# A first attention layer, then six local-attention and gated feed-forward layers

A Trainium2 kernel in raw Bass, and a series of changes to it. Each change is traced through the code, then its result is given.

The kernel runs attention over 16 sequences of 256 tokens, first with a small plain layer, then in `DEPTH` layers of windowed attention and gated feed-forward. In attention each sequence takes one slot of eight steps on PE, ACT, DVE and Pool. A slot handles the eight score quads of the current sequence and, between them, the projection items of the next one, as listed in `DEEP_STEPS` or `FIRST_STEPS`. Items pass through three PSUM work banks in turn, while `b.sq`, `b.m1`, `b.m2` and `b.rot` hold squares, products and rotated heads. Counting semaphores order all of this: PE raises `work_full`, ACT `work_read`, DVE `work_free`, Pool `rotated`, and the waits on them are computed from an item's place in the order or from its number.

## The inputs

The reference program's inputs, by name, type and shape:

~~~text
L0_attn_x: float32 [16, 256, 128]
L0_attn_w_qkv: float32 [384, 128]
L0_attn_b_qkv: float32 [384]
L0_attn_w_proj: float32 [128, 128]
L0_attn_b_proj: float32 [128]
L0_ffn_Wqkv: float32 [6, 128, 3072]
L0_ffn_q_scale: float32 [6, 64]
L0_ffn_k_scale: float32 [6, 64]
L0_ffn_Wo: float32 [6, 1024, 128]
L0_ffn_ln_g: float32 [6, 128]
L0_ffn_ln_b: float32 [6, 128]
L0_ffn_W1: float32 [6, 128, 682]
L0_ffn_b1: float32 [6, 682]
L0_ffn_W2: float32 [6, 341, 128]
L0_ffn_b2: float32 [6, 128]
~~~

## The kernel

This version passes the check below. Parts that the changes do not touch are left out, as marked.

~~~python
from contextlib import ExitStack
import numpy as np
import concourse.bass as bass
from concourse import mybir
ALU = mybir.AluOpType
ACT = mybir.ActivationFunctionType
F32 = mybir.dt.float32
BF16 = mybir.dt.bfloat16
I32 = mybir.dt.int32
AX_X = mybir.AxisListType.X
P = 128
SEQS, N_TOK, DIM = 16, 256, 128
TOKENS = SEQS * N_TOK
DEPTH = 6
HEADS, DIM_HEAD = 16, 64
INNER = HEADS * DIM_HEAD
DIM_INNER = int(DIM * 4 * 2 / 3)
HEAD_DIM0 = DIM // HEADS
SCALE0 = HEAD_DIM0 ** -0.5
QK_SCALE = 8.0
WINDOW = 32
BLOCK_Q = 64
BLOCK_K = BLOCK_Q + WINDOW
BLOCKS = N_TOK // BLOCK_Q
PADDED = N_TOK + WINDOW
QUADS = 8
UNIT = 512
UNITS = TOKENS // UNIT
LN_EPS = 1e-5
RSQRT_MAGIC = 1597463007.0
NEWTON_OPS = 11
FIRST_N = 2
F_CHUNKS = [(c * P, min(P, DIM_INNER - c * P)) for c in range(-(-DIM_INNER // P))]
NF = len(F_CHUNKS)
DEEP_STEPS = [
    ([("PJ", 0)], [("PJ", 1)], []),
    ([("PJ", 2)], [("PJ", 3)], []),
    ([("PJ", 4)], [("PJ", 5)], [("V", 0)]),
    ([("PJ", 6)], [("PJ", 7)], [("V", 1)]),
    ([("TQ", 0)], [("V", 2)], [("V", 3)]),
    ([("TQ", 1)], [("TK", 0)], [("V", 4)]),
    ([("TK", 1), ("TQ", 2)], [("TQ", 3)], [("V", 5), ("V", 6)]),
    ([("TK", 2)], [("TK", 3)], [("V", 7)]),
]
FIRST_STEPS = [
    ([("Q", 0)], [], []), ([("K", 0)], [], []), ([], [], [("V0", 0)]), ([], [], [("V0", 1)]),
    ([], [], [("V0", 2)]), ([], [], [("V0", 3)]), ([], [], []), ([], [], []),
]
STEPS = QUADS
PT_LAG, PV_LAG = 2, 3
PROJECT_STEP = 3
INPUT_STEP = 4
DRAIN = PROJECT_STEP + 1
class Geometry:
    def __init__(self, first):
        self.first = first
        self.steps = FIRST_STEPS if first else DEEP_STEPS
        order = [item for step in self.steps for place in step for item in place]
        assert len(order) % 3 == 0
        self.order = order
        self.index = {item: j for j, item in enumerate(order)}
        self.act_index = {item: j for j, item in enumerate(i for i in order if i[0] != "V0")}
        self.dve_index = {item: j for j, item in enumerate(i for i in order if i[0] not in ("V", "Q", "K"))}
        self.acts, self.dves = len(self.act_index), len(self.dve_index)
        self.items = len(order)
        self.quads_per_out = 4 if first else 2
        self.outs = QUADS // self.quads_per_out
# ... lines 68 to 71 left out
def counts(e, n, pers):
    if isinstance(n, int):
        c = {per: n * per for per in pers}
    else:
        c = {per: (e.snap(n * per) if per > 1 else n) for per in pers}
    return c, {per: v - per for per, v in c.items()}, {per: v + per for per, v in c.items()}
def bf16_parts_matmul(e, out, stat, moving, start, stop, skip=False):
    (sh, sl), (mh, ml) = stat, moving
    e.matmul(out, sh, mh, start=start, stop=False, skip_group_check=skip)
    e.matmul(out, sh, ml, start=False, stop=False, skip_group_check=skip)
    return e.matmul(out, sl, mh, start=False, stop=stop, skip_group_check=skip)
def rsqrt_op(e, i, x, y, a, src, floor, scale):
    if i == 0:
        return e.tensor_scalar(x, src, floor, scale, ALU.max, ALU.mult)
    if i == 1:
        return e.tensor_scalar(y.bitcast(I32), x.bitcast(I32), -0.5, RSQRT_MAGIC, ALU.mult, ALU.add)
    if i % 3 == 2:
        return e.tensor_tensor(a, y, y, ALU.mult)
    if i % 3 == 0:
        return e.scalar_tensor_tensor(a, a, -0.5, x, ALU.mult, ALU.mult)
    return e.scalar_tensor_tensor(y, a, 1.5, y, ALU.add, ALU.mult)
def quad_heads(g, m):
    t, quad = divmod(m, 4)
    if g.first:
        return t, 32 * quad, 32, [(r, 4 * quad + r) for r in range(4)]
    half, odd = divmod(quad, 2)
    return t, 64 * odd, 64, [(4 * half + j, 8 * half + 2 * j + odd) for j in range(4)]
class AttentionSems:
    def __init__(self, ctx, nc, tag):
        def sem(name):
            return ctx.enter_context(nc.semaphore(f"{tag}_{name}"))
# ... lines 103 to 123 left out
def pe_credit(e, g, s):
    e.sem_inc(s.work_full, FIRST_N * g.items)
    e.sem_inc(s.scores, FIRST_N * 8)
    e.sem_inc(s.pt_full, FIRST_N * 8)
    e.sem_inc(s.pv_full, FIRST_N * 8)
    e.sem_inc(s.proj_full, FIRST_N)
def act_credit(e, g, s):
    e.sem_inc(s.x_hi, FIRST_N * 2)
    e.sem_inc(s.work_read, FIRST_N * g.acts)
    e.sem_inc(s.exps, FIRST_N * 8)
    e.sem_inc(s.pt_copied, FIRST_N * 8)
    e.sem_inc(s.out_hi, FIRST_N * g.outs)
# ... lines 136 to 144 left out
def pool_credit(e, g, s):
    e.sem_inc(s.rotated, FIRST_N * 8)
    e.sem_inc(s.k_scaled, FIRST_N * 4)
    e.sem_inc(s.probs, FIRST_N * 8)
def pe_item(e, g, s, b, item, c, nxt):
    kind, u = item
    j = g.index[item]
    bank = b.work[j % 3]
    before = g.order[j - 3]
    if before in g.dve_index:
        e.wait_ge(s.work_free, c[g.dves] + g.dve_index[before] + 1 - (g.dves if j < 3 else 0))
    else:
        e.wait_ge(s.work_read, c[g.acts] + g.act_index[before] + 1 - (g.acts if j < 3 else 0))
    if kind == "PJ":
        isq, t, half = u // 4, (u % 4) // 2, u % 2
        col = (0 if isq else INNER) + 512 * half
        tok = slice(g.lead + P * t, g.lead + P * (t + 1))
        for k, (xp, wp) in enumerate([(b.xh, b.wh), (b.xh, b.wl), (b.xl, b.wh)]):
            mm = e.matmul(bank[:, :], xp[:, nxt, tok], wp[:, col:col + 512], start=(k == 0), stop=(k == 2))
    elif kind == "V":
        blk, half = divmod(u, 2)
        col = 2 * INNER + 512 * half
        tok = slice(BLOCK_Q * blk, BLOCK_Q * blk + BLOCK_K)
        for k, (xp, wp) in enumerate([(b.xh, b.wh), (b.xh, b.wl), (b.xl, b.wh)]):
            mm = e.matmul(bank[0:BLOCK_K, :], xp[:, nxt, tok], wp[:, col:col + 512], start=(k == 0), stop=(k == 2))
    elif kind in ("TQ", "TK"):
        if kind == "TQ":
            e.wait_ge(s.rotated, c[8] + 4 + u + 1)
            src = b.rot[:, 4 + u, :]
        else:
            e.wait_ge(s.k_scaled, c[4] + u + 1)
            src = b.rot[:, u, :]
        for p in range(4):
            mm = e.transpose(bank[:, P * p:P * (p + 1)], src[:, P * p:P * (p + 1)], b.ident[:, :])
    elif kind in ("Q", "K"):
        col = 0 if kind == "Q" else DIM
        tok = slice(g.lead, g.lead + N_TOK)
        mm = e.matmul(bank[:, 0:N_TOK], b.w0[:, col:col + P], b.x0[:, nxt, tok], start=True, stop=True)
    else:
        tok = slice(BLOCK_Q * u, BLOCK_Q * u + BLOCK_K)
        mm = e.matmul(bank[0:BLOCK_K, 0:DIM], b.x0[:, nxt, tok], b.w0[:, 2 * DIM:3 * DIM], start=True, stop=True)
    mm.then_inc(s.work_full, 1)
def pe_scores(e, g, s, b, m, c, par):
    t, row, rows, heads = quad_heads(g, m)
    bank = b.scores[m % 2]
    e.wait_ge(s.exps, c[8] + m - 1)
    if m == 0 and g.first:
        e.wait_ge(s.work_read, c[g.acts] + g.acts)
    elif m == 0:
        e.wait_ge(s.work_free, c[g.dves] + g.dve_index[("TK", 1)] + 1)
    elif m == 4 and not g.first:
        e.wait_ge(s.work_free, c[g.dves] + g.dves)
    mask = b.maskb[:, b.mask_of(g, t), :].unsqueeze(1).broadcast_to([P, 4, BLOCK_K])
    e.matmul(bank[:, 0:4 * BLOCK_K].rearrange("p (h k) -> p h k", h=4), b.identb[:, :], mask,
             start=True, stop=False, skip_group_check=True)
    r = slice(row, row + rows)
    for k in range(2):
        blk = 2 * t + k
        for j, (slot, _) in enumerate(heads):
            qs = slice(P * t + BLOCK_Q * k, P * t + BLOCK_Q * (k + 1))
            ks = slice(BLOCK_Q * blk, BLOCK_Q * blk + BLOCK_K)
            out = bank[64 * k:64 * k + 64, BLOCK_K * j:BLOCK_K * (j + 1)]
            stop = k == 1 and j == 3
            if g.first:
                last = e.matmul(out, b.q0[r, par, slot, qs], b.k0[r, par, ks], start=False, stop=stop, skip_group_check=True)
            else:
                last = bf16_parts_matmul(e, out, (b.qh[r, par, slot, qs], b.ql[r, par, slot, qs]),
                                         (b.kh[r, par, slot, ks], b.kl[r, par, slot, ks]), False, stop, skip=True)
    last.then_inc(s.scores, 1)
def pe_transpose_probs(e, g, s, b, m, c):
    e.wait_ge(s.probs, c[8] + m + 1)
    e.wait_ge(s.pt_copied, c[8] + m - 1)
    if m == 2:
        e.wait_ge(s.residual, c[1] + 0)
    for j in range(4):
        mm = e.transpose(b.pt[m % 2][0:BLOCK_K, P * j:P * (j + 1)], b.probs[:, m % 4, j, :], b.ident[:, :])
    mm.then_inc(s.pt_full, 1)
def pe_values(e, g, s, b, m, c, par):
# ... lines 223 to 232 left out
    for k in range(2):
        blk = 2 * t + k
        for j, (slot, h) in enumerate(heads):
            probs = b.ptf[:, m % 2, P * j + BLOCK_Q * k:P * j + BLOCK_Q * (k + 1)]
            if g.first:
# ... lines 238 to 240 left out
            else:
                col = P * (slot % 4) + BLOCK_Q * k
                mm = e.matmul(b.out[row:row + 64, col:col + BLOCK_Q],
                              b.v[:, par, blk, DIM_HEAD * h:DIM_HEAD * (h + 1)], probs, start=True, stop=True)
    mm.then_inc(s.pv_full, 1)
def pe_project(e, g, s, b, c):
    out = b.pt[0][:, 0:N_TOK]
    if g.first:
        e.wait_ge(s.out_hi, c[g.outs] + g.outs)
        mm = e.matmul(out, b.wo0[:, :], b.ot[:, :], start=True, stop=True)
    else:
        e.wait_ge(s.out_lo, c[g.outs] + g.outs)
        for p in range(g.chunks):
            mm = bf16_parts_matmul(e, out, (b.woh[:, p, :], b.wol[:, p, :]), (b.oth[:, p, :], b.otl[:, p, :]),
                                   p == 0, p == g.chunks - 1)
    mm.then_inc(s.proj_full, 1)
def lagging(m, lag, c, cp, par, prev, cur):
    if m >= lag:
        return (m - lag, c, par) if cur else None
    return (m - lag + QUADS, cp, 1 - par) if prev else None
def pe_slot(e, g, s, b, n, par, prev, cur, nxt):
    c, cp, cn = counts(e, n, (g.items, g.acts, g.dves, 8, 4, 2, g.outs, 1))
    for m in range(STEPS if cur else DRAIN):
        places = g.steps[m] if nxt else ([], [], [])
        if nxt and m == 0:
            e.wait_ge(s.x_hi if g.first else s.x_lo, cn[2] + 2)
        for item in places[0]:
            pe_item(e, g, s, b, item, cn, 1 - par)
        if cur:
            pe_scores(e, g, s, b, m, c, par)
        quad = lagging(m, PT_LAG, c, cp, par, prev, cur)
        if quad:
            pe_transpose_probs(e, g, s, b, quad[0], quad[1])
        for item in places[1]:
            pe_item(e, g, s, b, item, cn, 1 - par)
        quad = lagging(m, PV_LAG, c, cp, par, prev, cur)
        if quad:
            pe_values(e, g, s, b, *quad)
        if prev and m == PROJECT_STEP:
            pe_project(e, g, s, b, cp)
        for item in places[2]:
            pe_item(e, g, s, b, item, cn, 1 - par)
def pe_first_items(e, g, s, b, n):
    c, _, _ = counts(e, n, (g.items, g.acts, g.dves, 8, 4, 2))
    e.wait_ge(s.x_hi if g.first else s.x_lo, c[2] + 2)
    for step in g.steps:
        for item in step[0] + step[1] + step[2]:
            pe_item(e, g, s, b, item, c, 0)
def act_input(e, g, s, b, n, seq, par):
    c, _, _ = counts(e, n, (g.items, g.acts, g.dves, 2))
    e.wait_ge(s.work_full, c[g.items] - g.items)
    if g.first:
        e.activation(b.x0[:, par, g.lead:g.lead + N_TOK], b.X[:, bass.ds(seq * N_TOK, N_TOK)], ACT.Copy).then_inc(s.x_hi, 2)
# ... lines 294 to 296 left out
def dve_input(e, g, s, b, n, seq, par):
    if g.first:
        return
    c, _, _ = counts(e, n, (2,))
    a = g.lead
    for k, (r, d) in enumerate([(slice(0, 64), 0), (slice(64, P), 1)]):
        e.wait_ge(s.x_hi, c[2] + k + 1)
        e.tensor_tensor(b.xl[r, par, a + d:a + N_TOK], b.X[r, bass.ds(seq * N_TOK, N_TOK - d)],
                        b.xh[r, par, a + d:a + N_TOK], ALU.subtract).then_inc(s.x_lo, 1)
def act_item(e, g, s, b, item, c, nxt):
    kind, u = item
    j = g.index[item]
    bank = b.work[j % 3]
    if kind == "V0":
        return
    e.wait_ge(s.work_full, c[g.items] + j + 1)
    if kind == "PJ":
        if u >= 2:
            e.wait_ge(s.work_free, c[g.dves] + g.dve_index[("PJ", u - 2)] + 1)
        e.activation(b.sq[:, u % 2, :], bank[:, :], ACT.Square).then_inc(s.work_read, 1)
    elif kind == "V":
        blk, half = divmod(u, 2)
        e.activation(b.v[:, nxt, blk, 512 * half:512 * (half + 1)], bank[0:BLOCK_K, :], ACT.Copy).then_inc(s.work_read, 1)
    elif kind in ("TQ", "TK"):
        t, half = divmod(u, 2)
        dst, off = (b.qh, 0) if kind == "TQ" else (b.kh, g.lead)
        e.activation(dst[:, nxt, 4 * half:4 * half + 4, off + P * t:off + P * (t + 1)],
                     bank[:, :].rearrange("p (h t) -> p h t", h=4), ACT.Copy).then_inc(s.work_read, 1)
    elif kind == "Q":
        for r in range(4):
            op = e.activation(b.q0[:, nxt, r, :], bank[:, 0:N_TOK], ACT.Identity, bias=b.qbias[:, r:r + 1],
                              scale=b.rowmask[:, r:r + 1])
        op.then_inc(s.work_read, 1)
    else:
        e.activation(b.k0[:, nxt, g.lead:g.lead + N_TOK], bank[:, 0:N_TOK], ACT.Identity, bias=b.qkb[:, 1:2]).then_inc(s.work_read, 1)
def first_values(v, par, blk):
    flat = v[:, par, blk, 0:4 * (DIM + HEAD_DIM0)].rearrange("p (r x) -> p r x", r=4)
    return flat[:, :, 0:128].rearrange("p r (g y) -> p r g y", g=4)[:, :, :, 0:HEAD_DIM0]
def act_exp(e, g, s, b, m, c, par):
    t, row, rows, heads = quad_heads(g, m)
    if m == 0 and not g.first:
        e.wait_ge(s.newton, c[2 * NEWTON_OPS] + 2 * NEWTON_OPS)
    e.wait_ge(s.neg_max, c[8] + m + 1)
    e.wait_ge(s.pt_full, c[8] + m - 3)
    for j, (_, h) in enumerate(heads):
        scale = SCALE0 if g.first else b.rq[:, par, t * HEADS + h:t * HEADS + h + 1]
        op = e.activation(b.probs[:, m % 4, j, :], b.scores[m % 2][:, BLOCK_K * j:BLOCK_K * (j + 1)], ACT.Exp,
                          bias=b.nmax[:, m % 2, j:j + 1], scale=scale, accum_out=b.den[:, m % 4, j:j + 1])
    op.then_inc(s.exps, 1)
def act_copy_pt(e, g, s, b, m, c):
    e.wait_ge(s.pt_full, c[8] + m + 1)
    e.wait_ge(s.pv_full, c[8] + m - 1)
    e.activation(b.ptf[:, m % 2, :], b.pt[m % 2][0:BLOCK_K, :], ACT.Copy).then_inc(s.pt_copied, 1)
def out_views(g, b, i, part):
    t, half = divmod(i, 2)
    return (part[:, 4 * half:4 * half + 4, P * t:P * (t + 1)],
            b.out[:, :].rearrange("p (h t) -> p h t", h=4))
def act_out_hi(e, g, s, b, i, c):
    e.wait_ge(s.pv_full, c[8] + g.quads_per_out * (i + 1))
    if i == 0:
        e.wait_ge(s.proj_full, c[1] + 0)
    if g.first:
        e.activation(b.ot[:, P * i:P * (i + 1)], b.out[:, 0:P], ACT.Copy).then_inc(s.out_hi, 1)
    else:
        dst, src = out_views(g, b, i, b.oth)
        e.activation(dst, src, ACT.Copy).then_inc(s.out_hi, 1)
def out_number(g, quad):
    return quad // g.quads_per_out if (quad + 1) % g.quads_per_out == 0 else None
def act_slot(e, g, s, b, n, seq, par, prev, cur, nxt, with_input):
    c, cp, cn = counts(e, n, (g.items, g.acts, g.dves, 8, 4, 2, g.outs, 1, 2 * NEWTON_OPS))
    for m in range(STEPS if cur else DRAIN):
        places = g.steps[m] if nxt else ([], [], [])
        for item in places[0]:
            act_item(e, g, s, b, item, cn, 1 - par)
        if cur:
            act_exp(e, g, s, b, m, c, par)
        for item in places[1]:
            act_item(e, g, s, b, item, cn, 1 - par)
        quad = lagging(m, PT_LAG, c, cp, par, prev, cur)
        if quad:
            act_copy_pt(e, g, s, b, quad[0], quad[1])
        quad = lagging(m, PV_LAG, c, cp, par, prev, cur)
        if quad and out_number(g, quad[0]) is not None:
            act_out_hi(e, g, s, b, out_number(g, quad[0]), quad[1])
        for item in places[2]:
            act_item(e, g, s, b, item, cn, 1 - par)
        if with_input and m == INPUT_STEP:
            act_input(e, g, s, b, n + 2, seq + 2, par)
def act_first_items(e, g, s, b, n, seq):
    act_input(e, g, s, b, n, seq, 0)
    act_input(e, g, s, b, n + 1, seq + 1, 1)
    c, _, _ = counts(e, n, (g.items, g.acts, g.dves, 4, 1))
    for step in g.steps:
        for item in step[0] + step[1] + step[2]:
            act_item(e, g, s, b, item, c, 0)
def dve_item(e, g, s, b, item, c, nxt):
    kind, u = item
    j = g.index[item]
    bank = b.work[j % 3]
    if item not in g.dve_index:
        return
    if kind == "V0":
        e.wait_ge(s.work_full, c[g.items] + j + 1)
    else:
        e.wait_ge(s.work_read, c[g.acts] + g.act_index[item] + 1)
    if kind == "PJ":
        isq, t, half = u // 4, (u % 4) // 2, u % 2
        col = (0 if isq else 2 * HEADS) + HEADS * t + 8 * half
        e.tensor_reduce(b.ss[:, nxt, col:col + 8], b.sq[:, u % 2, :].rearrange("p (h d) -> p h d", h=8), AX_X, ALU.add)
        pj = bank[:, :].rearrange("p (h s d) -> p h s d", h=8, s=2)
        first = 0 if isq else 2
        cos = b.table[:, t, first, :].rearrange("p (s d) -> p s d", s=2).unsqueeze(1).broadcast_to([P, 8, 2, 32])
        sin = b.table[:, t, first + 1, :].rearrange("p (s d) -> p s d", s=2).unsqueeze(1).broadcast_to([P, 8, 2, 32])
        e.wait_ge(s.rotated, c[8] + u - 1)
        e.tensor_tensor(b.m1[:, u % 2, :].rearrange("p (h s d) -> p h s d", h=8, s=2), pj, cos, ALU.mult)
        e.tensor_tensor(b.m2[:, u % 2, :].rearrange("p (h s d) -> p h s d", h=8, s=2), pj[:, :, ::-1, :], sin,
                        ALU.mult).then_inc(s.work_free, 1)
    elif kind in ("TQ", "TK"):
        t, half = divmod(u, 2)
        hi, lo, off = (b.qh, b.ql, 0) if kind == "TQ" else (b.kh, b.kl, g.lead)
        where = (slice(None), nxt, slice(4 * half, 4 * half + 4), slice(off + P * t, off + P * (t + 1)))
        e.tensor_tensor(lo[where], bank[:, :].rearrange("p (h t) -> p h t", h=4), hi[where],
                        ALU.subtract).then_inc(s.work_free, 1)
    else:
        e.tensor_tensor(first_values(b.v, nxt, u), bank[0:BLOCK_K, 0:DIM].rearrange("p (g r d) -> p r g d", g=4, r=4),
                        b.vbias[:, :].rearrange("p (g r d) -> p r g d", g=4, r=4), ALU.add).then_inc(s.work_free, 1)
def dve_newton(e, g, s, b, i, c, nxt):
    isq, op = divmod(i, NEWTON_OPS)
    cols = slice(0, 2 * HEADS) if isq else slice(2 * HEADS, 4 * HEADS)
    if op == 0:
        last = g.dve_index[("PJ", 7 if isq else 3)]
        e.wait_ge(s.work_free, c[g.dves] + last + 1)
    e.wait_ge(s.newton, c[2 * NEWTON_OPS] + i)
    x, a = b.nx[:, cols], b.na[:, cols]
    y = b.rq[:, nxt, :] if isq else b.rk[:, :]
    scale = 1.0 / (QK_SCALE * QK_SCALE) if isq else 1.0
    rsqrt_op(e, op, x, y, a, b.ss[:, nxt, cols], 1e-24, scale).then_inc(s.newton, 1)
# ... lines 434 to 443 left out
        e.scalar_tensor_tensor(b.nmax[:, m % 2, :], b.rmax[:, m % 2, :], -1.0, b.rq[:, par, h0:h0 + 7:2],
                               ALU.mult, ALU.mult).then_inc(s.neg_max, 1)
def dve_recip(e, g, s, b, m, c):
    e.wait_ge(s.exps, c[8] + m + 1)
    e.reciprocal(b.rden[:, m % 4, :], b.den[:, m % 4, :]).then_inc(s.recip, 1)
def dve_out_lo(e, g, s, b, i, c):
    e.wait_ge(s.out_hi, c[g.outs] + i + 1)
    dst, src = out_views(g, b, i, b.otl)
    hi, _ = out_views(g, b, i, b.oth)
    e.tensor_tensor(dst, src, hi, ALU.subtract).then_inc(s.out_lo, 1)
def dve_residual(e, g, s, b, c, seq):
    e.wait_ge(s.proj_full, c[1] + 1)
    if g.first:
        x = b.X1[:, bass.ds(seq * N_TOK, N_TOK)]
        e.scalar_tensor_tensor(x, b.pt[0][:, 0:N_TOK], b.qkb[:, 2:3], x, ALU.add, ALU.add).then_inc(s.residual, 1)
    else:
        x = b.X[:, bass.ds(seq * N_TOK, N_TOK)]
        e.tensor_tensor(x, b.pt[0][:, 0:N_TOK], x, ALU.add).then_inc(s.residual, 1)
NEWTON_AT = {2: range(0, 5), 3: range(5, 11), 4: range(11, 16), 5: range(16, 22)}
def dve_slot(e, g, s, b, n, seq, par, prev, cur, nxt, with_input):
    c, cp, cn = counts(e, n, (g.items, g.acts, g.dves, 8, 4, 2, g.outs, 1, 2 * NEWTON_OPS))
    for m in range(STEPS if cur else DRAIN):
        places = g.steps[m] if nxt else ([], [], [])
        newton = list(NEWTON_AT.get(m, ())) if nxt and not g.first else []
        def step_newton():
            if newton:
                dve_newton(e, g, s, b, newton.pop(0), cn, 1 - par)
        if cur:
            dve_max(e, g, s, b, m, c, par)
        step_newton()
        for item in places[0]:
            dve_item(e, g, s, b, item, cn, 1 - par)
        step_newton()
        if cur:
            dve_recip(e, g, s, b, m, c)
        step_newton()
        for item in places[1]:
            dve_item(e, g, s, b, item, cn, 1 - par)
        step_newton()
        quad = lagging(m, PV_LAG, c, cp, par, prev, cur)
        if quad and not g.first and out_number(g, quad[0]) is not None:
            dve_out_lo(e, g, s, b, out_number(g, quad[0]), quad[1])
        step_newton()
        for item in places[2]:
            dve_item(e, g, s, b, item, cn, 1 - par)
        if prev and m == PROJECT_STEP:
            dve_residual(e, g, s, b, cp, seq - 1)
        if with_input and m == INPUT_STEP:
            dve_input(e, g, s, b, n + 2, seq + 2, par)
        while newton:
            step_newton()
def dve_first_items(e, g, s, b, n, seq):
    dve_input(e, g, s, b, n, seq, 0)
    dve_input(e, g, s, b, n + 1, seq + 1, 1)
    c, _, _ = counts(e, n, (g.items, g.acts, g.dves, 8, 4, 2 * NEWTON_OPS))
    for m, step in enumerate(g.steps):
        for item in step[0] + step[1] + step[2]:
            dve_item(e, g, s, b, item, c, 0)
        if not g.first:
            for i in NEWTON_AT.get(m, ()):
                dve_newton(e, g, s, b, i, c, 0)
def pool_rotate(e, g, s, b, u, c):
    e.wait_ge(s.work_free, c[g.dves] + g.dve_index[("PJ", u)] + 1)
    e.wait_ge(s.work_full, c[g.items] + g.index[("TQ", u - 4) if u >= 4 else ("TK", u)] + 1 - g.items)
    e.tensor_tensor(b.rot[:, u, :], b.m1[:, u % 2, :], b.m2[:, u % 2, :], ALU.add).then_inc(s.rotated, 1)
def pool_scale_k(e, g, s, b, u, c):
    if u == 0:
        e.wait_ge(s.newton, c[2 * NEWTON_OPS] + NEWTON_OPS)
        e.wait_ge(s.rotated, c[8] + 4)
    t, half = divmod(u, 2)
    rk = b.rk[:, t * HEADS + 8 * half:t * HEADS + 8 * half + 8].unsqueeze(2).broadcast_to([P, 8, DIM_HEAD])
    v = b.rot[:, u, :].rearrange("p (h d) -> p h d", h=8)
    e.tensor_tensor(v, v, rk, ALU.mult).then_inc(s.k_scaled, 1)
def pool_normalise(e, g, s, b, m, c):
    e.wait_ge(s.recip, c[8] + m + 1)
    p = b.probs[:, m % 4, :, :]
    e.tensor_tensor(p, p, b.rden[:, m % 4, :].unsqueeze(2).broadcast_to([P, 4, BLOCK_K]), ALU.mult).then_inc(s.probs, 1)
SCALE_K_AT = {4: (0,), 5: (1,), 6: (2, 3)}
def pool_items(e, g, s, b, m, c):
    if g.first:
        return
    for u in SCALE_K_AT.get(m, ()):
        pool_scale_k(e, g, s, b, u, c)
    for kind, u in g.steps[m][0] + g.steps[m][1] + g.steps[m][2]:
        if kind == "PJ":
            pool_rotate(e, g, s, b, u, c)
def pool_slot(e, g, s, b, n, cur, nxt):
    c, _, cn = counts(e, n, (g.items, g.acts, g.dves, 8, 4, 2 * NEWTON_OPS))
    if cur:
        for m in range(STEPS):
            pool_normalise(e, g, s, b, m, c)
            if nxt:
                pool_items(e, g, s, b, m, cn)
def pool_first_items(e, g, s, b, n):
    c, _, _ = counts(e, n, (g.items, g.acts, g.dves, 8, 4, 2 * NEWTON_OPS))
    for m in range(STEPS):
        pool_items(e, g, s, b, m, c)
def sequences(e, first_n, slot):
    slot(first_n, 0, 0, False, True, True, True)
    with e.Fori(0, (SEQS - 4) // 2) as i:
        for k in range(2):
            seq = e.snap(i * 2 + k + 1)
            slot(e.snap(first_n + seq), seq, 1 - k, True, True, True, True)
    for seq in range(SEQS - 3, SEQS + 1):
        slot(first_n + seq, seq, seq % 2, True, seq < SEQS, seq < SEQS - 1, seq < SEQS - 2)
def pe_attention(e, g, s, b, n):
    pe_first_items(e, g, s, b, n)
    sequences(e, n, lambda n, seq, par, prev, cur, nxt, inp: pe_slot(e, g, s, b, n, par, prev, cur, nxt))
def act_attention(e, g, s, b, n):
    act_first_items(e, g, s, b, n, 0)
    sequences(e, n, lambda n, seq, par, prev, cur, nxt, inp: act_slot(e, g, s, b, n, seq, par, prev, cur, nxt, inp))
def dve_attention(e, g, s, b, n):
    dve_first_items(e, g, s, b, n, 0)
    sequences(e, n, lambda n, seq, par, prev, cur, nxt, inp: dve_slot(e, g, s, b, n, seq, par, prev, cur, nxt, inp))
def pool_attention(e, g, s, b, n):
    pool_first_items(e, g, s, b, n)
    sequences(e, n, lambda n, seq, par, prev, cur, nxt, inp: pool_slot(e, g, s, b, n, cur, nxt))
class FfnSems:
    def __init__(self, ctx, nc, tag):
        def sem(name):
            return ctx.enter_context(nc.semaphore(f"{tag}_{name}"))
# ... lines 565 to 579 left out
def pe_ffn_credit(e, s):
    e.sem_inc(s.mean, UNITS)
    e.sem_inc(s.variance, UNITS)
    e.sem_inc(s.rstd, UNITS)
    e.sem_inc(s.up_full, NF * UNITS)
    e.sem_inc(s.down_full, UNITS)
def act_ffn_credit(e, s):
    e.sem_inc(s.shifted, UNITS)
    e.sem_inc(s.affine, UNITS)
    e.sem_inc(s.gelu, NF * UNITS)
def dve_ffn_credit(e, s):
    e.sem_inc(s.centred, UNITS)
    e.sem_inc(s.newton, NEWTON_OPS + 1)
    e.sem_inc(s.diag, UNITS)
    e.sem_inc(s.normed, UNITS)
    e.sem_inc(s.gated, NF * UNITS)
    e.sem_inc(s.residual, UNITS)
def pool_ffn_credit(e, s):
    e.sem_inc(s.squares, UNITS)
def unit(a, u):
    return a[:, bass.ds(u * UNIT, UNIT)]
def norm_source(b, plain, u):
    return unit(b.X1, u) if plain else b.xs[:, u % 2, :]
def stats_act(e, s, b, layer):
    base = layer * UNITS + UNITS
    for u in range(UNITS):
# ... lines 606 to 608 left out
        src = b.X[64:P, u * UNIT:(u + 1) * UNIT].rearrange("p (q t) -> p q t", t=N_TOK)
        e.activation(dst[:, :, 1:N_TOK], src[:, :, 0:N_TOK - 1], ACT.Copy).then_inc(s.shifted, 1)
def stats_pe(e, s, b, base, plain):
    for u in range(UNITS + 1):
# ... lines 613 to 624 left out
def stats_dve(e, s, b, base, plain):
    for u in range(UNITS):
        e.wait_ge(s.mean, base + u + 1)
        if u == 0:
            e.wait_ge(s.normed, base + 0)
        e.tensor_tensor(unit(b.xc, u), norm_source(b, plain, u), b.bank[u % 2][:, :], ALU.subtract).then_inc(s.centred, 1)
def stats_pool(e, s, b, base):
    for u in range(UNITS):
        e.wait_ge(s.centred, base + u + 1)
        e.wait_ge(s.variance, base + u - 1)
        e.tensor_tensor(b.sqc[:, u % 2, :], unit(b.xc, u), unit(b.xc, u), ALU.mult).then_inc(s.squares, 1)
def rstd_dve(e, s, b, base, base_newton):
    e.wait_ge(s.variance, base + UNITS)
    e.tensor_scalar(b.var[:, :], b.bank[2][:, 0:4 * UNITS], LN_EPS, None, ALU.add).then_inc(s.newton, 1)
    for i in range(NEWTON_OPS):
        e.wait_ge(s.newton, base_newton + i + 1)
        rsqrt_op(e, i, b.nx[:, 0:32], b.rstd[:, :], b.na[:, 0:32], b.var[:, :], 0.0, 1.0).then_inc(s.newton, 1)
def norm_dve_diag(e, s, b, base, base_newton, u, par):
    e.wait_ge(s.newton, base_newton + NEWTON_OPS + 1)
    e.wait_ge(s.rstd, base - 1)
    e.tensor_tensor(b.diag[:, par, :, :], b.ident[:, :].unsqueeze(1).broadcast_to([P, 4, P]),
                    b.rstd[:, bass.ds(u * 4, 4)].unsqueeze(2).broadcast_to([P, 4, P]), ALU.mult).then_inc(s.diag, 1)
def norm_pe(e, s, b, base, par):
    e.wait_ge(s.diag, base + 1)
    e.wait_ge(s.normed, base + 0)
    e.matmul(b.bank[0][:, :], b.ones[:, :], b.diag[:, par, :, :].rearrange("p a b -> p (a b)"), start=True, stop=True).then_inc(s.rstd, 1)
def norm_dve(e, s, b, base, u, dst):
    e.wait_ge(s.rstd, base + 1)
    e.tensor_tensor(unit(dst, u), unit(b.xc, u), b.bank[0][:, :], ALU.mult).then_inc(s.normed, 1)
def affine_act(e, s, b, base, base3, u, par):
    e.wait_ge(s.normed, base + 1)
    e.wait_ge(s.up_full, base3 - NF)
    e.activation(b.xn[:, par, :], unit(b.xc, u), ACT.Identity, bias=b.vec[:, 1:2], scale=b.vec[:, 0:1]).then_inc(s.affine, 1)
def up_pe(e, s, b, base, base3, par):
# ... lines 659 to 666 left out
def gelu_act(e, s, b, base3, par):
    for c, (at, size) in enumerate(F_CHUNKS):
        ring = (par + c) % 2
        e.wait_ge(s.up_full, base3 + c + 1)
        e.wait_ge(s.gated, base3 + c - 1)
        e.activation(b.ge[0:size, ring, :], b.bank[1 + 2 * ring][0:size, :], ACT.Gelu,
                     bias=b.vec[0:size, 5 + c:6 + c]).then_inc(s.gelu, 1)
def gate_dve(e, s, b, base, base3, par):
    e.wait_ge(s.down_full, base - 1)
    for c, (at, size) in enumerate(F_CHUNKS):
        ring = (par + c) % 2
        e.wait_ge(s.gelu, base3 + c + 1)
        e.scalar_tensor_tensor(b.h[0:size, par, c, :], b.bank[2 + 2 * ring][0:size, :], b.vec[0:size, 2 + c:3 + c],
                               b.ge[0:size, ring, :], ALU.add, ALU.mult).then_inc(s.gated, 1)
def down_pe(e, s, b, base, base3, par):
    e.wait_ge(s.gated, base3 + NF)
    e.wait_ge(s.residual, base - 1)
    for c, (at, size) in enumerate(F_CHUNKS):
        mm = e.matmul(b.bank[5 + par][:, :], b.w2[0:size, c, :], b.h[0:size, par, c, :], start=(c == 0), stop=(c == NF - 1))
    mm.then_inc(s.down_full, 1)
def down_dve(e, s, b, base, u, par):
    e.wait_ge(s.down_full, base + 1)
    x = unit(b.X, u)
    e.scalar_tensor_tensor(x, b.bank[5 + par][:, :], b.vec[:, 8:9], x, ALU.add, ALU.add).then_inc(s.residual, 1)
def ffn_units(e, base, step):
    def at(u):
        return e.snap(base + u), e.snap(base * NF + u * NF)
# ... lines 694 to 709 left out
def act_ffn(e, s, b, base):
    def step(u, par, at, k):
        if 0 <= k + 1 < UNITS:
            v = e.snap(u + 1)
            affine_act(e, s, b, *at(v), v, 1 - par)
        if 0 <= k < UNITS:
            gelu_act(e, s, b, at(u)[1], par)
    ffn_units(e, base, step)
# ... lines 718 to 731 left out
def build(nc, x_t, w0, wo0, vec0, vbias, masks, ident, inv_dim, ones, rope, rowmask, wqkv, qks, wo, w1, w2, vecs, out_t):
    with ExitStack() as ctx:
        def sb(name, shape, dt=F32):
            return ctx.enter_context(nc.sbuf_tensor(name, shape, dt))
        def sem(name):
            return ctx.enter_context(nc.semaphore(name))
        b = Buffers()
        b.bank = [ctx.enter_context(nc.psum_tensor(f"bank{i}", [P, 512], F32)) for i in range(8)]
# ... lines 740 to 742 left out
        W_ATT = 3 * INNER + INNER
        watt_f = sb("watt_f32", [P, W_ATT])
        watt = [sb(f"watt_{k}", [P, W_ATT], BF16) for k in ("hi", "lo")]
        wffn = sb("wffn", [P, 2 * DIM_INNER + NF * DIM])
        b.wh, b.wl = (w[:, 0:3 * INNER] for w in watt)
        b.woh, b.wol = (w[:, 3 * INNER:].rearrange("p (c d) -> p c d", c=INNER // P) for w in watt)
        b.w1 = wffn[:, 0:2 * DIM_INNER]
        b.w2 = wffn[:, 2 * DIM_INNER:].rearrange("p (c d) -> p c d", c=NF)
        w0_sb = sb("w_first", [P, 4 * DIM])
        b.w0, b.wo0 = w0_sb[:, 0:3 * DIM], w0_sb[:, 3 * DIM:]
# ... lines 753 to 757 left out
        rope_sb = sb("rope", [P, 2, 4, DIM_HEAD])
        qks_sb = sb("qks", [P, 4, DIM_HEAD])
        b.table = sb("table", [P, 2, 4, DIM_HEAD])
        b.rowmask = sb("rowmask", [P, 4])
        b.qkb = sb("bias0", [P, 3])
        b.vbias = sb("vbias0", [BLOCK_K, DIM])
        vecs_sb = sb("vecs", [P, DEPTH, 9])
        b.vec = sb("vec", [P, 9])
        qbuf = sb("qbuf", [P, 2 * 2 * 8 * N_TOK // 2])
        kbuf = sb("kbuf", [P, 2 * 2 * 8 * PADDED], BF16)
        vbuf = sb("vbuf", [P, 2 * BLOCKS * INNER])
        q4 = qbuf[:, :].bitcast(BF16).rearrange("p (h a s t) -> p h a s t", h=2, a=2, s=8)
        b.qh, b.ql = q4[:, 0], q4[:, 1]
        k4 = kbuf[:, :].rearrange("p (h a s t) -> p h a s t", h=2, a=2, s=8)
        b.kh, b.kl = k4[:, 0], k4[:, 1]
        b.v = vbuf[0:BLOCK_K, :].rearrange("p (a s t) -> p a s t", a=2, s=BLOCKS)
        b.q0 = qbuf[:, 0:2 * 4 * N_TOK].rearrange("p (a s t) -> p a s t", a=2, s=4)
        b.k0 = kbuf[:, :].bitcast(F32)[:, 0:2 * PADDED].rearrange("p (a t) -> p a t", a=2)
        rotbuf = sb("rotbuf", [P, 8 * 512])
        b.rot = rotbuf[:, :].rearrange("p (s d) -> p s d", s=8)
        mbuf = sb("mbuf", [P, 4 * 512])
        m4 = mbuf[:, :].rearrange("p (k s d) -> p k s d", k=2, s=2)
        b.m1, b.m2 = m4[:, 0], m4[:, 1]
        b.sq = sb("sq", [P, 2, 512])
        b.ss = sb("ss", [P, 2, 4 * HEADS])
        b.nx, b.na = sb("newton_x", [P, 4 * HEADS]), sb("newton_a", [P, 4 * HEADS])
        b.rk, b.rq = sb("rk", [P, 2 * HEADS]), sb("rq", [P, 2, 2 * HEADS])
        b.rmax, b.nmax = sb("rmax", [P, 2, 4]), sb("nmax", [P, 2, 4])
        b.den, b.rden = sb("den", [P, 4, 4]), sb("rden", [P, 4, 4])
        b.probs = sb("probs", [P, 4, 4, BLOCK_K])
        b.ptf = sb("probs_t", [BLOCK_K, 2, 512])
        otbuf = sb("outs_t", [P, 8 * N_TOK])
        b.oth, b.otl = (otbuf[:, 4 * N_TOK * k:4 * N_TOK * (k + 1)].bitcast(BF16).rearrange("p (c t) -> p c t", c=8)
                        for k in range(2))
        b.ot = otbuf[:, 0:N_TOK]
        xbuf = sb("inputs", [P, 2 * PADDED])
        b.xh, b.xl = (xbuf[:, PADDED * k:PADDED * (k + 1)].bitcast(BF16).rearrange("p (a t) -> p a t", a=2)
                      for k in range(2))
        b.x0 = xbuf[:, :].rearrange("p (a t) -> p a t", a=2)
        b.qbias = sb("qbias0", [P, 4])
        def pair(a, at, n=2):
            return a[:, at:at + n * UNIT].rearrange("p (s t) -> p s t", s=n)
        b.xc = vbuf[:, 0:TOKENS]
        b.xn = pair(vbuf, TOKENS)
        b.xs = pair(qbuf, 0)
        b.sqc = pair(qbuf, 2 * UNIT)
        b.ge = pair(qbuf, 2 * UNIT)
        b.diag = pair(mbuf, 2 * UNIT).rearrange("p s (a t) -> p s a t", a=4)
        b.h = rotbuf[:, 0:2 * NF * UNIT].rearrange("p (s c t) -> p s c t", s=2, c=NF)
        b.var, b.rstd = sb("var", [P, 4 * UNITS]), sb("rstd", [P, 4 * UNITS])
        g0, g1 = Geometry(True), Geometry(False)
        loaded, att_loaded, ffn_loaded = sem("loaded"), sem("att_loaded"), sem("ffn_loaded")
        loads = [(b.X1[:, :], x_t), (b.ident[:, :], ident), (b.inv_dim[:, :], inv_dim), (b.ones[:, :], ones),
                 (maskf[:, :, :], masks), (rope_sb[:, :, :, :], rope), (b.rowmask[:, :], rowmask), (b.qkb[:, :], vec0),
                 (b.vbias[:, :], vbias), (vecs_sb[:, :, :], vecs), (b.w0, w0), (b.wo0, wo0)]
        with nc.Block() as block:
            @block.sync
            def _(sp):
                for dst, src in loads:
                    sp.dma_start(dst, src).then_inc(loaded, 16)
            @block.gpsimd
            def _(pool):
                pool.memset(kbuf[:, :], 0.0)
                pool.memset(xbuf[:, :], 0.0)
            @block.vector
            def _(dve):
                dve.wait_ge(loaded, 16 * len(loads))
                dve.tensor_copy(b.identb[:, :], b.ident[:, :])
                dve.tensor_copy(b.maskb[:, :, :], maskf)
                dve.tensor_tensor(b.qbias[:, :], b.rowmask[:, :], b.qkb[:, 0:1].broadcast_to([P, 4]), ALU.mult)
        def load_attention_weights(sp, layer):
            sp.dma_start(watt_f[:, 0:3 * INNER], wqkv[layer, :, :].rearrange("a p d -> p (a d)")).then_inc(att_loaded, 16)
            sp.dma_start(watt_f[:, 3 * INNER:].rearrange("p (c d) -> p c d", c=INNER // P),
                         wo[layer, :, :].rearrange("a (c p) d -> p (a c) d", p=P)).then_inc(att_loaded, 16)
            sp.dma_start(qks_sb[:, :, :], qks[layer, :, :, :].rearrange("a p k d -> p (a k) d")).then_inc(att_loaded, 16)
        def load_ffn_weights(sp, layer):
            sp.dma_start(wffn[:, 0:2 * DIM_INNER], w1[layer, :, :].rearrange("a p d -> p (a d)")).then_inc(ffn_loaded, 16)
            sp.dma_start(b.w2, w2[layer, :, :].rearrange("a (c p) d -> p (a c) d", p=P)).then_inc(ffn_loaded, 16)
# ... lines 836 to 839 left out
                def _(pe):
                    pe_ffn_credit(pe, s)
                    stats_pe(pe, s, b, UNITS, True)
                    for u in range(UNITS):
                        norm_pe(pe, s, b, UNITS + u, u % 2)
                @block.gpsimd
                def _(pool):
                    pool_ffn_credit(pool, s)
                    stats_pool(pool, s, b, UNITS)
# ... lines 849 to 859 left out
            def _(dve):
                dve.memset(vbuf[:, :], 0.0)
# ... lines 862 to 864 left out
            def _(sp):
                load_attention_weights(sp, bass.ds(0, 1))
            @block.tensor
            def _(pe):
                pe_credit(pe, g0, s0)
                pe_attention(pe, g0, s0, b, FIRST_N)
            @block.scalar
            def _(act):
                act_credit(act, g0, s0)
                act_attention(act, g0, s0, b, FIRST_N)
            @block.vector
            def _(dve):
                dve_credit(dve, g0, s0)
                dve_attention(dve, g0, s0, b, FIRST_N)
            @block.gpsimd
            def _(pool):
                pool_credit(pool, g0, s0)
                pool_attention(pool, g0, s0, b, FIRST_N)
# ... lines 883 to 888 left out
            def _(dve):
                dve.memset(kbuf[:, :], 0.0)
                dve.memset(xbuf[:, :], 0.0)
# ... lines 892 to 955 left out
        with nc.Block() as block:
            @block.vector
            def _(dve):
                for u in range(UNITS):
                    dve.tensor_tensor(unit(b.X1, u), unit(b.X1, u), unit(b.X, u), ALU.add).then_inc(summed, 1)
            @block.sync
            def _(sp):
                for u in range(UNITS):
                    sp.wait_ge(summed, u + 1)
                    sp.dma_start(unit(out_t, u), unit(b.X1, u)).then_inc(stored, 16)
                sp.wait_ge(stored, 16 * UNITS)
# ... lines 967 to 998 left out
def kernel(L0_attn_x, L0_attn_w_qkv, L0_attn_b_qkv, L0_attn_w_proj, L0_attn_b_proj, L0_ffn_Wqkv,
# ... lines 1000 to 1003 left out
    def arr(a):
        return np.ascontiguousarray(np.asarray(a))
# ... lines 1006 to 1029 left out
    args = {k: nc.dram_tensor(f"in_{k}", v.shape, mybir.dt.from_np(v.dtype), kind="ExternalInput").ap()
            for k, v in arrays.items()}
    out = nc.dram_tensor("out_t", (DIM, TOKENS), F32, kind="ExternalOutput").ap()
# ... lines 1033 to 1036 left out
~~~

## The check

Each version is built for the chip and then run in the instruction-level simulator with its race detector on. The run must end, and the outputs must be finite and agree with the reference within bounds. A version can fail by a data race (a PSUM bank conflict among them), a semaphore race, a deadlock, NaN or inf, wrong values, a read of memory that it has not written, or a refusal by the build. The simulator fills memory that was never written with NaN and refuses most reads of bytes that still belong to an earlier tile.

## Change 1, to the kernel above

~~~diff
--- before.py
+++ after.py
@@ -36,11 +36,11 @@
     ([("PJ", 0)], [("PJ", 1)], []),
     ([("PJ", 2)], [("PJ", 3)], []),
     ([("PJ", 4)], [("PJ", 5)], [("V", 0)]),
-    ([("PJ", 6)], [("PJ", 7)], [("V", 1)]),
-    ([("TQ", 0)], [("V", 2)], [("V", 3)]),
-    ([("TQ", 1)], [("TK", 0)], [("V", 4)]),
-    ([("TK", 1), ("TQ", 2)], [("TQ", 3)], [("V", 5), ("V", 6)]),
-    ([("TK", 2)], [("TK", 3)], [("V", 7)]),
+    ([("TQ", 0)], [("PJ", 6)], [("V", 1)]),
+    ([("TQ", 1)], [("PJ", 7)], [("V", 2)]),
+    ([("TK", 0)], [("TQ", 2)], [("V", 3), ("V", 4)]),
+    ([("TK", 1)], [("TQ", 3)], [("V", 5), ("TK", 2)]),
+    ([("TK", 3)], [("V", 6)], [("V", 7)]),
 ]
 FIRST_STEPS = [
     ([("Q", 0)], [], []), ([("K", 0)], [], []), ([], [], [("V0", 0)]), ([], [], [("V0", 1)]),
@@ -170,7 +170,7 @@
     elif kind in ("TQ", "TK"):
         if kind == "TQ":
             e.wait_ge(s.rotated, c[8] + 4 + u + 1)
-            src = b.rot[:, 4 + u, :]
+            src = b.rot[:, 4 + u % 2, :]
         else:
             e.wait_ge(s.k_scaled, c[4] + u + 1)
             src = b.rot[:, u, :]
@@ -264,10 +264,10 @@
         places = g.steps[m] if nxt else ([], [], [])
         if nxt and m == 0:
             e.wait_ge(s.x_hi if g.first else s.x_lo, cn[2] + 2)
+        if cur:
+            pe_scores(e, g, s, b, m, c, par)
         for item in places[0]:
             pe_item(e, g, s, b, item, cn, 1 - par)
-        if cur:
-            pe_scores(e, g, s, b, m, c, par)
         quad = lagging(m, PT_LAG, c, cp, par, prev, cur)
         if quad:
             pe_transpose_probs(e, g, s, b, quad[0], quad[1])
@@ -366,15 +366,15 @@
     c, cp, cn = counts(e, n, (g.items, g.acts, g.dves, 8, 4, 2, g.outs, 1, 2 * NEWTON_OPS))
     for m in range(STEPS if cur else DRAIN):
         places = g.steps[m] if nxt else ([], [], [])
-        for item in places[0]:
-            act_item(e, g, s, b, item, cn, 1 - par)
         if cur:
             act_exp(e, g, s, b, m, c, par)
-        for item in places[1]:
+        for item in places[0]:
             act_item(e, g, s, b, item, cn, 1 - par)
         quad = lagging(m, PT_LAG, c, cp, par, prev, cur)
         if quad:
             act_copy_pt(e, g, s, b, quad[0], quad[1])
+        for item in places[1]:
+            act_item(e, g, s, b, item, cn, 1 - par)
         quad = lagging(m, PV_LAG, c, cp, par, prev, cur)
         if quad and out_number(g, quad[0]) is not None:
             act_out_hi(e, g, s, b, out_number(g, quad[0]), quad[1])
@@ -459,7 +459,7 @@
     else:
         x = b.X[:, bass.ds(seq * N_TOK, N_TOK)]
         e.tensor_tensor(x, b.pt[0][:, 0:N_TOK], x, ALU.add).then_inc(s.residual, 1)
-NEWTON_AT = {2: range(0, 5), 3: range(5, 11), 4: range(11, 16), 5: range(16, 22)}
+NEWTON_AT = {2: range(0, 5), 3: range(5, 11), 5: range(11, 16), 6: range(16, 22)}
 def dve_slot(e, g, s, b, n, seq, par, prev, cur, nxt, with_input):
     c, cp, cn = counts(e, n, (g.items, g.acts, g.dves, 8, 4, 2, g.outs, 1, 2 * NEWTON_OPS))
     for m in range(STEPS if cur else DRAIN):
@@ -504,8 +504,14 @@
                 dve_newton(e, g, s, b, i, c, 0)
 def pool_rotate(e, g, s, b, u, c):
     e.wait_ge(s.work_free, c[g.dves] + g.dve_index[("PJ", u)] + 1)
-    e.wait_ge(s.work_full, c[g.items] + g.index[("TQ", u - 4) if u >= 4 else ("TK", u)] + 1 - g.items)
-    e.tensor_tensor(b.rot[:, u, :], b.m1[:, u % 2, :], b.m2[:, u % 2, :], ALU.add).then_inc(s.rotated, 1)
+    if u < 4:
+        e.wait_ge(s.work_full, c[g.items] + g.index[("TK", u)] + 1 - g.items)
+        slot = u
+    else:
+        i = g.index[("TQ", u - 6)] if u >= 6 else g.index[("TQ", u - 2)] - g.items
+        e.wait_ge(s.work_full, c[g.items] + i + 1)
+        slot = 4 + u % 2
+    e.tensor_tensor(b.rot[:, slot, :], b.m1[:, u % 2, :], b.m2[:, u % 2, :], ALU.add).then_inc(s.rotated, 1)
 def pool_scale_k(e, g, s, b, u, c):
     if u == 0:
         e.wait_ge(s.newton, c[2 * NEWTON_OPS] + NEWTON_OPS)
@@ -773,8 +779,8 @@
         b.v = vbuf[0:BLOCK_K, :].rearrange("p (a s t) -> p a s t", a=2, s=BLOCKS)
         b.q0 = qbuf[:, 0:2 * 4 * N_TOK].rearrange("p (a s t) -> p a s t", a=2, s=4)
         b.k0 = kbuf[:, :].bitcast(F32)[:, 0:2 * PADDED].rearrange("p (a t) -> p a t", a=2)
-        rotbuf = sb("rotbuf", [P, 8 * 512])
-        b.rot = rotbuf[:, :].rearrange("p (s d) -> p s d", s=8)
+        rotbuf = sb("rotbuf", [P, 6 * 512])
+        b.rot = rotbuf[:, :].rearrange("p (s d) -> p s d", s=6)
         mbuf = sb("mbuf", [P, 4 * 512])
         m4 = mbuf[:, :].rearrange("p (k s d) -> p k s d", k=2, s=2)
         b.m1, b.m2 = m4[:, 0], m4[:, 1]
@@ -803,7 +809,7 @@
         b.sqc = pair(qbuf, 2 * UNIT)
         b.ge = pair(qbuf, 2 * UNIT)
         b.diag = pair(mbuf, 2 * UNIT).rearrange("p s (a t) -> p s a t", a=4)
-        b.h = rotbuf[:, 0:2 * NF * UNIT].rearrange("p (s c t) -> p s c t", s=2, c=NF)
+        b.h = rotbuf[:, :].rearrange("p (s c t) -> p s c t", s=2, c=NF)
         b.var, b.rstd = sb("var", [P, 4 * UNITS]), sb("rstd", [P, 4 * UNITS])
         g0, g1 = Geometry(True), Geometry(False)
         loaded, att_loaded, ffn_loaded = sem("loaded"), sem("att_loaded"), sem("ffn_loaded")
~~~

The change reorders `DEEP_STEPS`, moves `pe_scores` and `act_exp` ahead of the step's first items, shifts `NEWTON_AT`, and shrinks `b.rot` to six slots, with two shared by the q rotations. Two things are to be checked: whether `pool_rotate` overwrites a shared `b.rot` slot only after the `TQ` transpose of its previous contents, and whether every wait in the new order is met by work that can precede it.

Rotations 4 to 7 now go to slots 4, 5, 4, 5, and `("TQ", 0)` to `("TQ", 3)` read `4 + u % 2`, the same slots. TQ0 and TQ1 have indices 7 and 10, and rotations 6 and 7 wait for `work_full` at `c` plus 8 and 11. Rotations 4 and 5 wait for the previous sequence's TQ2 and TQ3. The Trainium skill's TensorE page says matmuls complete in program order, so each overwrite follows its read.

TQ0 in step 3 needs rotation 4 from Pool's step 2; rotation 6 needs TQ0, which PE issues ahead of PJ6. TK0 to TK3, in steps 5, 6, 6, 7, need scalings from Pool's steps 4, 5, 6, 6. Step 6's scaling follows quad 6's `recip`, which needs nothing after TK1.

Newton operation 11, in step 5, waits for ten `work_free` increments, and DVE's steps 0 to 4 hold ten items. Of the exponentials, `pe_scores` waits for those through quad m-2, and `act_exp` waits for the maximum of that step's scores, which lead the step on PE. `act_copy_pt`, now ahead of `places[1]`, waits for transposes that PE also issues ahead of those items. The wait at `("TK", 1)`, 13, covers TQ0, TQ1 and TK0 at 6, 8 and 10. No wait looks ahead.

Verdict: it passes the check.

Result: the version passed the check.

## Change 2, to the kernel above

~~~diff
--- before.py
+++ after.py
@@ -36,11 +36,11 @@
     ([("PJ", 0)], [("PJ", 1)], []),
     ([("PJ", 2)], [("PJ", 3)], []),
     ([("PJ", 4)], [("PJ", 5)], [("V", 0)]),
-    ([("PJ", 6)], [("PJ", 7)], [("V", 1)]),
-    ([("TQ", 0)], [("V", 2)], [("V", 3)]),
-    ([("TQ", 1)], [("TK", 0)], [("V", 4)]),
-    ([("TK", 1), ("TQ", 2)], [("TQ", 3)], [("V", 5), ("V", 6)]),
-    ([("TK", 2)], [("TK", 3)], [("V", 7)]),
+    ([("TQ", 0)], [("PJ", 6)], [("V", 1)]),
+    ([("TQ", 1)], [("PJ", 7)], [("V", 2)]),
+    ([("TK", 0)], [("TQ", 2)], [("V", 3), ("V", 4)]),
+    ([("TK", 1)], [("TQ", 3)], [("V", 5), ("TK", 2)]),
+    ([("TK", 3)], [("V", 6)], [("V", 7)]),
 ]
 FIRST_STEPS = [
     ([("Q", 0)], [], []), ([("K", 0)], [], []), ([], [], [("V0", 0)]), ([], [], [("V0", 1)]),
~~~

The change reorders the items of `DEEP_STEPS` from the fourth step on and leaves the engine code and `NEWTON_AT` as they were. Two things are to be checked: whether the `work_free` wait at `("TK", 1)` in `pe_scores` still covers all operands of its first quads, and whether `dve_slot` issues `("PJ", 7)` before the `dve_newton` operation that waits for it.

In the new order `("TK", 1)` has `dve_index` 12, so `pe_scores` at m 0 waits for 13 increments. Quads 0 to 3 have `t` 0 and read what TQ0, TQ1, TK0 and TK1 write, at 6, 8, 10 and 12. All are covered, and at m 4 the wait is for all 16. This place holds.

`("PJ", 7)` now stands in `places[1]` of step 4 with `dve_index` 9, while `NEWTON_AT` still has `4: range(11, 16)`. Operation 11 runs on DVE right after `dve_max` of step 4, ahead of that step's items, and waits for `work_free` at `c[g.dves]` plus 10. Steps 0 to 3 give only eight increments: PJ0 to PJ5, TQ0 and PJ6. The ninth and tenth, TQ1 and PJ7, come behind the wait on DVE itself.

The others pile up behind. PE stops at `("TK", 0)`, index 13, whose bank was TQ1's, needing plus 9 where the count is plus 8. ACT stops at the same item for `work_full`, and Pool at quad 4's `recip`. DVE cannot release itself, so the first deep `dve_slot` deadlocks.

Verdict: it deadlocks.

Result: the version deadlocked.

~~~text
DeadlockException: Deadlock detected!
simulate(): machine quiescent with 7 timeline(s) still parked — deadlock:
  Core 0: DVE waits for an instruction of its own.
  The program has branches, so an instruction said to be still to come may never run.
  Core 0: DVE is stuck at I-9174 (RegisterAlu, just before kernel.py:85): deep_work_free (Sem158) is 56 and must be >= 58. DVE I-8838 (TensorTensor, kernel.py:412) adds 1 on each pass of its loop, and DVE is stuck in that loop at I-9174; 95 more instructions would add to it.
  Core 0: SP is stuck at I-11730 (FusedRegOps, just before kernel.py:834): ffn_residual (Sem189) is 8 and must be >= 16. DVE I-10809 (TensorScalarPtr, kernel.py:690) would add 1, but comes 757 instructions after I-9174, where DVE is stuck; 5 more instructions would add to it.
[cut]
~~~

## Change 3, on top of change 1

~~~diff
--- before.py
+++ after.py
@@ -373,8 +373,6 @@
         quad = lagging(m, PT_LAG, c, cp, par, prev, cur)
         if quad:
             act_copy_pt(e, g, s, b, quad[0], quad[1])
-        for item in places[1]:
-            act_item(e, g, s, b, item, cn, 1 - par)
         quad = lagging(m, PV_LAG, c, cp, par, prev, cur)
         if quad and out_number(g, quad[0]) is not None:
             act_out_hi(e, g, s, b, out_number(g, quad[0]), quad[1])
~~~

The change removes from `act_slot` the loop that runs `act_item` over `places[1]` after `act_copy_pt`. Two things are to be checked: whether `work_read` still reaches every count that `pe_item` and `dve_item` derive from `act_index`, and whether `b.sq`, `b.qh`, `b.kh` and `b.v` still receive the results of all items of each sequence.

`places[1]` holds PJ1, PJ3, PJ5, PJ6, PJ7, TQ2, TQ3 and V6, so `act_slot` now raises `work_read` 16 times per sequence where `act_index` counts 24. `FIRST_STEPS` has nothing in that place, and `act_first_items` still runs all items, so the shortage begins in the first deep slot. In step 0 ACT runs `act_exp` for quad 0 and the Square of `("PJ", 0)`, which brings `work_read` to `cn` plus 1. DVE handles PJ0 and `dve_recip`, then in `dve_item` for `("PJ", 1)` waits for `c[g.acts] + g.act_index[item] + 1`, plus 2.

ACT's next increment is PJ2's in step 1, but `act_exp` for quad 1 stands before it and waits for `neg_max` at `c[8]` plus 2. DVE raises that in `dve_max` of step 1, behind its wait in step 0. DVE waits for ACT and ACT for DVE: deadlock.

The buffers are short as well: `b.sq` lacks the squares of five items, `b.qh` the results of TQ2 and TQ3, `b.v` that of V6; `b.kh` loses none. The circle at PJ1 comes before any of these could be used.

Verdict: it deadlocks.

Result: the version deadlocked.

~~~text
DeadlockException: Deadlock detected!
simulate(): machine quiescent with 12 timeline(s) still parked — deadlock:
  Core 0: DVE waits for ACT, ACT waits for DVE.
  The program has branches, so an instruction said to be still to come may never run.
  Core 0: DVE is stuck at I-8826 (TensorReduce, kernel.py:403): deep_work_read (Sem157) is 73 and must be >= 74. ACT I-7088 (Activation, kernel.py:316) adds 1 on each pass of its loop, and ACT is stuck in that loop at I-7226; 103 more instructions would add to it.
  Core 0: ACT is stuck at I-7226 (RegisterAlu, just before kernel.py:343): deep_neg_max (Sem164) is 17 and must be >= 18. DVE I-8811 (TensorScalarPtr, kernel.py:442) adds 1 on each pass of its loop, and DVE is stuck in that loop at I-8826; 47 more instructions would add to it.
[cut]
~~~
